# A change to a kernel

A Trainium2 kernel in raw Bass. Each change is traced through the code before it is run; then its result is given, and at the end why.

## The inputs

The reference program's inputs, by name, type and shape:

~~~text
x: float32 [4, 512, 128]
ctx_1024: float32 [4, 32, 128]
g_xattn: float32 [1]
g_ffn: float32 [1]
L0_xattn_qkv_w: float32 [384, 128]
L0_xattn_qkv_b: float32 [384]
L0_xattn_sa_out_w: float32 [128, 128]
L0_xattn_sa_out_b: float32 [128]
L0_xattn_in_proj_w: float32 [384, 128]
L0_xattn_in_proj_b: float32 [384]
L0_xattn_mha_out_w: float32 [128, 128]
L0_xattn_mha_out_b: float32 [128]
L0_xattn_lin1_w: float32 [512, 128]
L0_xattn_lin1_b: float32 [512]
L0_xattn_lin2_w: float32 [128, 512]
L0_xattn_lin2_b: float32 [128]
L0_xattn_ln1_g: float32 [128]
L0_xattn_ln1_b: float32 [128]
L0_xattn_ln2_g: float32 [128]
L0_xattn_ln2_b: float32 [128]
L0_xattn_ln3_g: float32 [128]
L0_xattn_ln3_b: float32 [128]
L0_ffn_w_q: float32 [1024, 128]
L0_ffn_w_k: float32 [256, 128]
L0_ffn_w_v: float32 [256, 128]
L0_ffn_w_o: float32 [128, 1024]
L0_ffn_g1: float32 [128]
L0_ffn_g2: float32 [128]
L0_ffn_w_gate: float32 [8, 128]
L0_ffn_w1: float32 [8, 448, 128]
L0_ffn_w3: float32 [8, 448, 128]
L0_ffn_w2: float32 [8, 128, 448]
~~~

## The kernel

This version passes the check below. Parts that the changes do not touch are left out, as marked.

~~~python
from contextlib import ExitStack
import numpy as np
import concourse.bass as bass
from concourse import mybir
ALU = mybir.AluOpType
ACT = mybir.ActivationFunctionType
AX_X = mybir.AxisListType.X
F32 = mybir.dt.float32
F32R = mybir.dt.float32r
BF16 = mybir.dt.bfloat16
U32 = mybir.dt.uint32
U16 = mybir.dt.uint16
P = 128
B, S, D = 4, 512, 128
# ... lines 15 to 21 left out
H, KVH = 8, 2
REP = H // KVH
E_, FFN = 8, 448
FT = E_ * FFN // P
# ... lines 26 to 31 left out
G = B * H
# ... lines 33 to 72 left out
def block_kernel(nc, x_in, cst_in, pack_in, rows_in, raw0_in, raw1_in, raw2_in, raw3_in, rope_in, mask_in,
                 out, rw_dram):
    with ExitStack() as ctx:
        def sem(name):
            return ctx.enter_context(nc.semaphore(name))
# ... lines 78 to 153 left out
        up_hi = sb(ctx, "up_hi", [P, 4, S], F32R)
        up_lo = sb(ctx, "up_lo", [P, 4, S], F32R)
# ... lines 156 to 163 left out
        up = sb(ctx, "up", [P, 2, S])
        wexp = sb(ctx, "weighted", [P, S])
        bank = [ctx.enter_context(nc.psum_tensor(f"bank{i}", [P, 512], F32)) for i in range(8)]
# ... lines 167 to 215 left out
        q_mm, qcs_s, q_s, qk_s, rowmax_s, exp_s, rinv_s, probs_s, pt_s, pthi_s, ptlo_s, pv_s, o_s = (sem(n) for n in
# ... lines 217 to 226 left out
        gu_s, silu_s, up_s, uphi_s, uplo_s, down_s, comb_e, acc_s, moeT_s, fin_s = (sem(n) for n in
# ... lines 228 to 280 left out
        W2_STEP = G - H - LAG
        def w2_uses(g):
            at = (g - G) * W2_USES // LAG
            return range(at, at + W2_USES // LAG) if g >= G else ()
# ... lines 285 to 305 left out
        def _(sp):
# ... lines 307 to 320 left out
            for b in range(B):
                sp.wait_ge(rwT_s, b + 1)
                sp.dma_start(rw_dram[b], rwT[:, :]).then_inc(rw_stored, 16)
                if b == B - 2:
                    sp.wait_ge(q_mm, 2 * G)
                    sp.wait_ge(rw_stored, 16)
                    sp.dma_start(RWB[:, :, :], rw_dram[0].partition_broadcast(P)).then_inc(rw_loaded, 16)
            with sp.Fori(1, B) as b:
# ... lines 329 to 339 left out
        def _(pe):
# ... lines 341 to 468 left out
            def post_H(b, f):
                pe.wait_ge(o_s, (b + 1) * H)
                misc_free(h_s, 2 * b + f + 1)
                for t in range(NT2):
                    for h in range(H):
                        o = oT[:, (b * H + h) % O_SLOTS, :]
                        ins = pe.matmul(tok(bank[6], t), tok(o, f * NT2 + t), WoT[:, h, :],
                                        start=(h == 0), stop=(h == H - 1))
                ins.then_inc(wo_s, 1)
            def post_T4(b, bk=bank[6]):
                pe.wait_ge(hn_s, b + 1)
                if b < B - 1:
                    misc_free(hnlo_s, b + 1)
                transpose_tiles(bk, lambda t: Z[:, b, t, :]).then_inc(t4_s, 1)
# ... lines 483 to 525 left out
            def probs_T(g, part):
# ... lines 527 to 532 left out
                if part == 2 and g + LAG >= G:
                    pe.wait_ge(exp_s, 3 * G)
# ... lines 535 to 539 left out
            def pv(g):
# ... lines 541 to 546 left out
                if g:
                    pe.wait_ge(o_s, g)
                for kt in range(NT):
                    w = Vint[:, b % 2, kt, h // REP, :]
                    c = slice(PT_AT[kt], PT_AT[kt] + PT_N[kt])
                    dst = bank[7][:, S - PT_N[kt]:S]
                    pe.matmul(dst, w, PTh[:, c], start=(kt == 0), stop=False)
                    ins = pe.matmul(dst, w, PTl[:, c], start=False, stop=(kt == NT - 1))
                ins.then_inc(pv_s, 1)
            def w2_T(n):
                k, upper = divmod(n, 2)
                pe.wait_ge(w2deq_s, -(-(k + 1) * PAIR // W2G))
                if n < 3:
                    pe.wait_ge(exp_s, 3 * G)
                    pe.wait_ge(qcs_s, 2 * G)
                else:
                    pe.wait_ge(w2lo_s, n - 2)
                rows = slice(64, 128) if upper else slice(0, 64)
                for c in range(4):
                    for par in range(2):
                        at = D // 2 + (2 * k + par) * FFN + c * P - (D // 2 if upper else 0)
                        w = 64 if (c == 3 and not upper) else P
                        ins = pe.transpose(w2_bank(n)[0:w, (2 * c + par) * 64:(2 * c + par + 1) * 64],
                                           RAW1[rows, at:at + w], CST[rows, CS["ident"][0] + rows.start:
                                                                      CS["ident"][0] + rows.stop])
                ins.then_inc(w2t_s, 1)
            prep_T3(0)
            pe.wait_ge(x2_s, 2)
            for t in range(NT):
                prep_kv(0, t)
            q_half(0, 0)
            q_half(0, 1)
            for kv in range(KVH):
                prep_kT(0, kv)
            pe.wait_ge(x2_s, B)
            for g in range(G + LAG):
                b, hs = divmod(g, H)
                if g + 1 < G:
                    q_half(g + 1, 0)
                if g >= LAG:
                    probs_T(g - LAG, 0)
                    probs_T(g - LAG, 1)
                if g < G:
                    scores(g, 0, 1)
                if g >= LAG:
                    probs_T(g - LAG, 2)
                if b + 1 < B:
                    if hs == 0:
                        prep_T3(b + 1)
                    elif hs <= 3:
                        prep_kv(b + 1, (0, 2, 3)[hs - 1])
                if g in RWT_AT:
                    post_rwT(RWT_AT.index(g))
                if g < G:
                    scores(g, 1, 2)
                if g + 1 < G:
                    q_half(g + 1, 1)
                if g < G:
                    scores(g, 2, 3)
                if b + 1 < B and hs == 1:
                    prep_kv(b + 1, 1)
                if 1 <= b < B:
                    if hs in (LAG, LAG + 1):
                        post_H(b - 1, hs - LAG)
                    {4: post_T4, 5: post_logits}.get(hs, lambda b_: None)(b - 1)
                if b + 1 < B and hs == H - 1:
                    prep_kT(b + 1, 0)
                if 1 <= b < B and hs == 0:
                    prep_kT(b, 1)
                for n in w2_uses(g):
# ... lines 617 to 624 stand in the diff
                    dst = bank[2 * gu_slot(j) + k][:, :]
                    pe.matmul(dst, w[:, j, :], hnT_hi[:, bass.ds(b, 1), :], start=True, stop=False)
                    ins = pe.matmul(dst, w[:, j, :], hnT_lo[:, bass.ds(b, 1), :], start=False, stop=True)
                ins.then_inc(gu_s, 1)
            def down(b, j):
                k, s = divmod(j, PAIR)
                pe.wait_ge(uplo_s, b * FT + (j + 1))
                jobs = []
                if s <= 3:
                    jobs.append((2 * k, slice(0, P if s < 3 else 64), s == 0, s == 3))
                if s >= 3:
                    jobs.append((2 * k + 1, slice(64 if s == 3 else 0, P), s == 3, s == PAIR - 1))
                for e, rows, first, last in jobs:
                    if first:
                        pe.wait_ge(comb_e, b * E_ + (e - 2 + 1 + EXP_GRANT))
                        if e == 1:
                            pe.wait_ge(fin_s, b + 1)
                    dst = bank[6 + e % 2][:, :]
                    r = j % 4
                    pe.matmul(dst, W2T_hi[rows, j, :], up_hi[rows, r, :], start=first, stop=False)
                    pe.matmul(dst, W2T_hi[rows, j, :], up_lo[rows, r, :], start=False, stop=False)
                    ins = pe.matmul(dst, W2T_lo[rows, j, :], up_hi[rows, r, :], start=False, stop=last)
                ins.then_inc(down_s, 1)
            def moe_T(b):
                pe.wait_ge(acc_s, b * (E_ - 1) + (E_ - 1))
                transpose_tiles(bank[7], lambda t: tok(accT, t)).then_inc(moeT_s, 1)
            pe.wait_ge(w2lo_s, W2_USES)
# ... lines 652 to 663 stand in the diff
                    post_rwT(B - 1, bank[7])
                    pe.wait_ge(rwT_s, B)
            with pe.Fori(1, B) as b:
                for j in range(FT):
                    gate_up(b, j)
                    if j < 3:
                        down(b - 1, FT - 3 + j)
                    else:
                        down(b, j - 3)
                    if j == 5:
                        moe_T(b - 1)
            for j in range(FT - 3, FT):
                down(B - 1, j)
            moe_T(B - 1)
        @block.vector
        def _(dve):
            own = Tally(dve, vec_own)
            def stats(k, b, src, ready=stats_s):
                idx = B * k + b
                for t in range(NT):
                    ins = dve.bn_stats(bnst[:, idx % 2, t, :], src(t))
                own.step(ins)
                own.wait()
                for t in range(NT):
                    ins = dve.bn_aggr(mv[:, idx * NT + t, :], bnst[:, idx % 2, t, :])
                own.step(ins)
                own.wait()
                dve.tensor_scalar(veps[:, idx * NT:(idx + 1) * NT], mv[:, idx * NT:(idx + 1) * NT, 1], EPS, None,
                                  ALU.add).then_inc(ready, 1)
            def normalise(k, b, src):
                idx = B * k + b
                dve.wait_ge(rstd_s, idx + 1)
                dve.wait_ge(stats_s, idx + 1)
                for t in range(NT):
                    c = idx * NT + t
                    ins = dve.tensor_scalar(Z[:, b, t, :], src(t), mv[:, c, 0:1], rstd[:, c:c + 1],
                                            ALU.subtract, ALU.mult)
                ins.then_inc(z_s, 1)
            def layer_norm(k, wait, src, between=lambda b: None):
                for b in range(B + 1):
                    if b < B:
                        wait(b)
                        stats(k, b, lambda t: src(b, t))
                        between(b)
                    if b >= 1:
                        normalise(k, b - 1, lambda t: src(b - 1, t))
            def quant_params(mx, mn, scl, inv, lo, hi, tmp):
                own.wait()
                own.step(dve.tensor_tensor(tmp, mx, mn, ALU.subtract))
                own.wait()
                own.step(dve.tensor_scalar(scl, tmp, 1e-5, 1.0 / QMAX, ALU.max, ALU.mult))
                own.wait()
                own.step(dve.reciprocal(inv, scl))
                own.wait()
                own.step(dve.tensor_tensor(tmp, mn, inv, ALU.mult))
                own.wait()
                own.step(dve.tensor_scalar(lo, tmp, MAGIC, MAGIC - QMAX, ALU.add, ALU.max))
                own.wait()
                own.step(dve.tensor_scalar(hi, lo, MAGIC, QMAX, ALU.min, ALU.add))
                return dve.tensor_scalar(tmp, lo, MAGIC, None, ALU.min)
            def quant_weights(g):
                q0, n = QG[g]
                c = slice(q0, q0 + n)
                dve.wait_ge(raw_s[g], 16)
                own.step(dve.tensor_reduce(qmax[:, c], raw_span(q0, n), AX_X, ALU.max))
                own.step(dve.tensor_reduce(qmin[:, c], raw_span(q0, n), AX_X, ALU.min))
                quant_params(qmax[:, c], qmin[:, c], qscl[:, c], qinv[:, c], qlo[:, c], qhi[:, c], qtmp[:, c])\
                    .then_inc(qpar_s, 1)
# ... lines 732 to 753 left out
            def read_weights_T(u0, n):
                for u in range(u0, u0 + n):
                    kind, dst = wt_dst(u)
                    src = tiles(bank[4 + u % 4])
                    if u == WT_SPLIT:
                        dve.wait_ge(wt_act, wt_read_counts(u)[0])
                        dve.tensor_tensor(dst[1], src, dst[0].bitcast(F32), ALU.subtract).then_inc(wt_dve, 1)
# ... lines 761 to 788 left out
            for b in range(B + 1):
                if b < B:
# ... lines 791 to 796 left out
                    for half in range(2):
                        ins = dve.tensor_tensor(
# ... lines 799 to 801 left out
                            .to_broadcast([P, 2 * XH, NM]), ALU.subtract)
# ... lines 803 to 817 left out
            def after_mlp(b):
# ... lines 819 to 822 left out
                for t in range(NT):
                    c = idx * NT + t
                    ins = dve.scalar_tensor_tensor(tok(qxT[:, b, :], t), tok(bank_of(0, b), t), mv[:, c, 0:1],
                                                   Gt[:, :], ALU.subtract, ALU.mult)
# ... lines 827 to 834 left out
            def norm_x2(b):
                dve.wait_ge(comb_s, b + 1)
                dve.wait_ge(stats4_s, b + 1)
                for t in range(NT):
                    i = b * NT + t
                    ins = dve.tensor_scalar(Z[:, b, t, :], X[:, i, :], mv[:, 4 * B * NT + i, 0:1],
                                            rms_t[:, 0, i:i + 1], ALU.subtract, ALU.mult)
                ins.then_inc(xn_s, 1)
            def prep_T3(b):
                dve.wait_ge(xnhi_s, b + 1)
                dve.scalar_tensor_tensor(xnT_lo[:, b, :], bank[6][:, :], cs("g1"), xnT_hi[:, b, :].bitcast(F32),
                                         ALU.mult, ALU.subtract).then_inc(xnlo_s, 1)
# ... lines 847 to 858 left out
            def w2_lo(n):
                k, upper = divmod(n, 2)
                dve.wait_ge(w2hi_s, n + 1)
                for ins in w2_parts(k, upper, lambda rows, dst, src: dve.tensor_tensor(
                        w2v(W2T_lo, rows, dst), src, w2v(W2T_hi, rows, dst).bitcast(F32), ALU.subtract)):
# ... lines 864 to 896 left out
            def probsT_lo(g, part):
# ... lines 898 to 900 left out
                for kt, at in parts:
# ... lines 902 to 904 left out
                    ins = dve.scalar_tensor_tensor(PTl[:, c:c + w], bank[bk][:, at:at + w],
                                                   kvscl[:, v:v + 1], PTh[:, c:c + w].bitcast(F32),
                                                   ALU.mult, ALU.subtract)
                ins.then_inc(ptlo_s, 1)
            def post_H(b, f):
                dve.wait_ge(wo_s, 2 * b + f + 1)
                dve.wait_ge(hid_s, b + 1)
                hb = Hres[:, b * NT + f * NT2:b * NT + (f + 1) * NT2, :]
                dve.tensor_tensor(hb, tiles(bank[6], NT2), hb, ALU.add).then_inc(h_s, 1)
            def mean_square(b):
                dve.wait_ge(h_s, 2 * b + 2)
                for t in range(NT):
                    i = b * NT + t
                    ins = dve.tensor_tensor_reduce(out=hsq[:, :], in0=Hres[:, i, :], in1=Hres[:, i, :], scale=1.0,
                                                   scalar=0.0, op0=ALU.mult, op1=ALU.add,
                                                   accum_out=rms_t[:, 1, i:i + 1])
                    if t < NT - 1:
                        own.step(ins)
                        own.wait()
                ins.then_inc(hms_s, 1)
            def post_T4(b):
                dve.wait_ge(hnhi_s, b + 1)
                dve.scalar_tensor_tensor(hnT_lo[:, b, :], bank[7 if b == B - 1 else 6][:, :], cs("g2"), hnT_hi[:, b, :].bitcast(F32),
                                         ALU.mult, ALU.subtract).then_inc(hnlo_s, 1)
            def post_logits(b):
# ... lines 930 to 933 left out
                dve.tensor_tensor(Lg[:, 1, :, :], lg, Lg[:, 0, :, 0:1].to_broadcast([P, NT, E_]), ALU.subtract)\
# ... lines 935 to 978 left out
                if b == 0:
                    clip_w3(0)
                    clip_w3(1)
                if 2 <= b <= 3:
                    norm_x2(b - 2)
                if b == B - 1:
                    dve.wait_ge(wt_s, WT_U)
                    prep_T3(0)
            dve.wait_ge(xb_s, B)
            dve.wait_ge(qrot_s, 1)
            for pt in (PTh, PTl):
                dve.memset(pt[:, PT_AT[3]:PT_AT[3] + P].bitcast(F32), 0.0).then_inc(ptz_s, 1)
            prep_kv(0, 0, NT)
            q_cs(0, 0)
            for t in range(NT):
                clip_k(0, t)
            dve.wait_ge(kvclip_s, NT)
            dve.wait_ge(rope_s, 32)
            for t in range(NT2, NT):
                rotate_keys(dve, own, KVY, ROPE, kvscl,
                            EB[:, 2, 0:2 * KVH * P].rearrange("p (a k c) -> p a k c", a=2, c=P), 0, t)\
                    .then_inc(krope_dve, 1)
                dve.wait_ge(krope_dve, t - NT2 + 1)
            q_cs(0, 1)
            for b in range(2, B):
                norm_x2(b)
            for t in range(NT):
                dve.wait_ge(vy_s, t + 1)
                for n in range(KVH, 2 * KVH):
                    c = t * 2 * KVH + n
                    ins = dve.tensor_scalar(KVY[:, t, n, :], KVY[:, t, n, :], kvtmp[:, c:c + 1], kvhi[:, c:c + 1],
                                            ALU.max, ALU.min)
                ins.then_inc(vclip_s, 1)
            for g in range(G + LAG):
                b, hs = divmod(g, H)
                if g + 1 < G:
                    q_cs(g + 1, 0)
                if g >= LAG:
                    probsT_lo(g - LAG, 0)
                    probsT_lo(g - LAG, 1)
                if 1 <= g <= G:
                    inv_sum(g - 1)
                if g >= LAG:
                    probsT_lo(g - LAG, 2)
                if b + 1 < B and hs == 0:
                    prep_T3(b + 1)
                if g < G:
                    row_max(g, 0, 2)
                if g + 1 < G:
                    q_cs(g + 1, 1)
                if g < G:
                    row_max(g, 2, 3)
                if b + 1 < B:
                    for t in {4: (0, 1), 5: (2,), 6: (3,)}.get(hs, ()):
                        clip_k(b + 1, t)
                if 0 <= g - 1 - W2_STEP < FT // W2G:
                    clip_w2(g - 1 - W2_STEP)
                if g in W2_RANGE_AT:
                    reduce_w2(Q_W2 + W2G * W2_RANGE_AT.index(g), W2G)
                if 1 <= b < B:
                    if hs in (LAG, LAG + 1):
                        post_H(b - 1, hs - LAG)
                        if hs > LAG:
                            mean_square(b - 1)
                    {4: post_T4, 5: post_logits}.get(hs, lambda b_: None)(b - 1)
                if g in ROUTE_AT:
                    route(ROUTE_AT.index(g))
                if b + 1 < B and hs in (2, 3):
# ... lines 1047 to 1055 stand in the diff
                k = e // 2
                dve.wait_ge(down_s, b * FT + (k * PAIR + (4 if e % 2 == 0 else PAIR)))
                if e == 0:
                    dve.wait_ge(rw_loaded, b * 16 + 16)
                    if not isinstance(b, int):
                        dve.wait_ge(moeT_s, b)
                    dve.tensor_tensor(accT[:, :], bank[6][:, :], RWB[:, e, :], ALU.mult).then_inc(comb_e, 1)
                    return
                if e > 1 or not isinstance(b, int):
                    dve.wait_ge(acc_s, b * (E_ - 1) + (e - 1))
                dve.tensor_tensor(wexp[:, :], bank[6 + e % 2][:, :], RWB[:, e, :], ALU.mult).then_inc(comb_e, 1)
                dve.wait_ge(comb_e, b * E_ + (e + 1 + EXP_GRANT))
                dve.tensor_tensor(accT[:, :], accT[:, :], wexp[:, :], ALU.add).then_inc(acc_s, 1)
            def final(b):
                dve.wait_ge(moeT_s, b + 1)
                dve.wait_ge(hx_s, b + 1)
                xb = X[:, bass.ds(b * NT, NT), :]
                dve.scalar_tensor_tensor(xb, tiles(bank[7]), tgate[:, 1:2], xb, ALU.mult, ALU.add)\
                   .then_inc(fin_s, 1)
            def step_C(b, j):
                dve.wait_ge(silu_s, b * FT + (j + 1))
                if j >= 2 or not isinstance(b, int):
                    dve.wait_ge(uplo_s, b * FT + (j - 1))
                dve.scalar_tensor_tensor(up[:, j % 2, :], bank[2 * gu_slot(j) + 1][:, :],
                                         qscl[:, Q_W3 + j:Q_W3 + j + 1], sil[:, j % 2, :],
                                         ALU.mult, ALU.mult).then_inc(up_s, 1)
                if j % PAIR == 6:
                    weigh(b, 2 * (j // PAIR))
                if j % PAIR == 2 and j >= PAIR:
# ... lines 1085 to 1097 stand in the diff
                    step_C(b, j)
                    if j == 2:
                        weigh(b - 1, E_ - 1)
                    if j == 5:
                        final(b - 1)
            for e in (E_ - 1,):
                weigh(B - 1, e)
            final(B - 1)
        @block.scalar
        def _(act):
            def scale_weights(g, first=0):
                q0, n = QG[g]
                q0, n = q0 + first, n - first
                act.wait_ge(qpar_s, g + 1)
                for q in range(q0, q0 + n):
                    ins = act.activation(raw_tile(q), raw_tile(q), ACT.Identity, bias=cs("magic"),
                                         scale=qinv[:, q:q + 1])
                ins.then_inc(qy_s, 1)
            def read_weights_T(u0, n):
                for u in range(u0, u0 + n):
                    if not wt_by_act(u):
                        continue
                    kind, dst = wt_dst(u)
                    src = tiles(bank[4 + u % 4])
                    act.wait_ge(wt_s, u + 1)
                    if kind == "int":
                        act.activation(dst, src, ACT.Identity, bias=cs("neg_magic")).then_inc(wt_act, 1)
                    elif kind == "copy":
                        act.activation(dst, src, ACT.Copy).then_inc(wt_act, 1)
                    else:
                        act.activation(dst[0], src, ACT.Copy).then_inc(wt_act, 1)
            act.wait_ge(cst_in_s, 16)
            act.activation(tgate[:, :], cs("gates"), ACT.Tanh).then_inc(tanh_s, 1)
            act.wait_ge(set_mm, 3)
            act.activation(kvx[:, 0, :], bank[6][:, 0:B * NM], ACT.Identity, bias=cs("bk")).then_inc(set_kv, 1)
            act.activation(kvx[:, 1, :], bank[6][:, P:P + B * NM], ACT.Identity, bias=cs("bv")).then_inc(set_kv, 1)
            for b in range(B):
                act.wait_ge(t0_s, b + 1)
                act.activation(tgtT[:, b, :], bank_of(0, b)[:, :], ACT.Copy).then_inc(tgtT_s, 1)
            for b in range(B):
                act.wait_ge(set_vo_mm, b + 1)
                act.activation(VO[:, b, :, :], tiles(bank[7], XHALF), ACT.Copy).then_inc(set_vo, 1)
            scale_weights(0)
            for b in range(B):
                act.wait_ge(t1_s, b + 1)
                act.activation(x1T[:, b, :], bank_of(0, b)[:, :], ACT.Identity, bias=cs("ln1b"),
                               scale=cs("ln1g")).then_inc(x1T_s, 1)
            for b in range(B):
                act.wait_ge(qx_s, b + 1)
                act.activation(qxT[:, b, :], bank_of(1, b)[:, :], ACT.Identity, bias=cs("bq")).then_inc(qxT_s, 1)
            for b in range(B):
                act.activation(x1T[:, b, :], x1T[:, b, :], ACT.Identity, bias=cs("mha_b")).then_inc(x1b_s, 1)
            for b in range(B):
                act.wait_ge(xsub_s, b + 1)
                act.activation(EA[:, b, 0:NT * XM], EA[:, b, 0:NT * XM], ACT.Exp,
                               scale=float(D // XH) ** -0.5).then_inc(xexp_s, 1)
            for b in range(B):
                for j in range(XHALF):
                    act.wait_ge(xat_s, 2 * b + j + 1)
                    act.activation(EA[:, b, NT * XM + j * S:NT * XM + (j + 1) * S], bank_of(j, b)[:, :],
                                   ACT.Copy).then_inc(xatT_s, 1)
            scale_weights(1, FT // 2)
            read_weights_T(0, WU_A)
            for b in range(B):
                act.wait_ge(t2_s, b + 1)
                act.activation(x2T[:, b, :], bank_of(1, b)[:, :], ACT.Identity, bias=cs("ln2b"),
                               scale=cs("ln2g")).then_inc(x2T_s, 1)
            for pair in range(2):
# ... lines 1166 to 1242 left out
            def read_o(g):
                b, h = divmod(g, H)
                act.wait_ge(pv_s, g + 1)
                if g >= O_SLOTS:
                    act.wait_ge(wo_s, 2 * ((g - O_SLOTS) // H + 1))
                act.activation(oT[:, g % O_SLOTS, :], bank[7][:, :], ACT.Copy).then_inc(o_s, 1)
            def post_T4(b):
                act.wait_ge(t4_s, b + 1)
                act.activation(hnT_hi[:, b, :], bank[7 if b == B - 1 else 6][:, :], ACT.Copy, scale=cs("g2")).then_inc(hnhi_s, 1)
            def post_exp(b):
                act.wait_ge(lsub_s, b + 1)
                act.activation(Lg[:, 2, :, :], Lg[:, 1, :, :], ACT.Exp).then_inc(lexp_s, 1)
            def post_rwT(b):
                act.wait_ge(rwt_mm, b + 1)
                if b:
                    act.wait_ge(rw_stored, 16 * b)
                act.activation(rwT[:, :], bank[7 if b == B - 1 else 6][0:E_, :], ACT.Copy).then_inc(rwT_s, 1)
            prep_T3(0)
            for t in range(NT):
                copy_kv(0, t)
            for t in range(NT):
                scale_kv(0, t, 0, KVH)
            for t in range(NT):
                scale_kv(0, t, KVH, 2 * KVH, vy_s)
            for kv in range(KVH):
                prep_kT(0, kv)
            for g in range(G + LAG):
                b, hs = divmod(g, H)
                for part in range(3):
                    if g >= LAG:
                        probsT_hi(g - LAG, part)
                    if part < 2 and 1 <= g <= G:
                        exps(g - 1, part + 1, part + 2)
                if b + 1 < B:
                    if hs == 0:
                        prep_T3(b + 1)
                    elif hs <= 3:
                        copy_kv(b + 1, (0, 2, 3)[hs - 1])
                if g in RWT_AT:
                    post_rwT(RWT_AT.index(g))
                if g < G:
                    exps(g, 0, 1)
                if b + 1 < B and hs == 1:
                    copy_kv(b + 1, 1)
                if 1 <= b < B:
                    {4: post_T4, 5: post_exp}.get(hs, lambda b_: None)(b - 1)
                if b + 1 < B and hs == H - 1:
                    prep_kT(b + 1, 0)
                if 1 <= b < B and hs == 0:
                    prep_kT(b, 1)
                if b + 1 < B:
                    for t in {3: (0, 1), 4: (2,), 5: (3,)}.get(hs, ()):
                        scale_kv(b + 1, t)
                if 0 <= g - W2_STEP < FT // W2G:
                    scale_w2(g - W2_STEP)
                for n in w2_uses(g):
                    w2_hi(n)
                if g >= LAG:
                    read_o(g - LAG)
            act.wait_ge(pv_s, G)
            act.wait_ge(ptlo_s, 3 * G)
            def step_C(b, j):
                act.wait_ge(gu_s, b * FT + (j + 1))
                act.wait_ge(up_s, b * FT + (j - 1 + GU_GRANT))
                act.activation(sil[:, j % 2, :], bank[2 * gu_slot(j)][:, :], ACT.Silu,
                               scale=qscl[:, Q_W1 + j:Q_W1 + j + 1]).then_inc(silu_s, 1)
            def split_hi(b, j):
                act.wait_ge(up_s, b * FT + (j + 1 + GU_GRANT))
                if j >= 4 or not isinstance(b, int):
                    act.wait_ge(down_s, b * FT + (j - 3))
# ... lines 1313 to 1323 stand in the diff
            split_hi(0, FT - 1)
            with act.Fori(1, B) as b:
                for j in range(FT):
                    step_C(b, j)
                    if j:
                        split_hi(b, j - 1)
                split_hi(b, FT - 1)
        @block.gpsimd
        def _(pool):
            own = Tally(pool, pool_own)
            pool.memset(nhalf[:, :], -0.5).then_inc(nhalf_s, 1)
            pool.memset(RAW1[:, 0:D // 2], 0.0).then_inc(nhalf_s, 1)
            pool.memset(brow[:, :], 0.0).then_inc(row0_s, 1)
            pool.memset(ONES0[:, :], 0.0).then_inc(row0_s, 1)
            pool.wait_ge(row0_s, 2)
            pool.memset(ONES0[0:1, :], 1.0).then_inc(row0_s, 1)
            pool.wait_ge(nhalf_s, 2)
            def inv_std(k, b, stats=stats_s, ready=rstd_s, first=0):
                idx = B * k + b
                c = slice(idx * NT, (idx + 1) * NT)
                pool.wait_ge(stats, idx + 1 - first)
                pool.tensor_tensor(rstd[:, c], veps[:, c], nhalf[:, :], ALU.pow).then_inc(ready, 1)
            def dequant(q0, n, ready):
                for q in range(q0, q0 + n):
                    ins = pool.tensor_scalar(raw_tile(q), raw_tile(q), -MAGIC, qscl[:, q:q + 1], ALU.add, ALU.mult)
                ins.then_inc(ready, 1)
            for b in range(B):
                inv_std(0, b)
            def scale(q0, n):
                for q in range(q0, q0 + n):
                    ins = pool.tensor_scalar(raw_tile(q), raw_tile(q), qinv[:, q:q + 1], MAGIC, ALU.mult, ALU.add)
                return ins
            for b in range(B):
                inv_std(1, b)
            for b in range(B):
                pool.wait_ge(xrs_s, b + 1)
                e = EA[:, b, 0:NT * XM].rearrange("p (g m) -> p g m", m=NM)
                pool.tensor_tensor(e, e, xrs[:, b, :].unsqueeze(2).to_broadcast([P, NT * XH, NM]), ALU.mult)\
                    .then_inc(xp_s, 1)
            pool.wait_ge(qclip_s, 1)
            dequant(Q_WKV, NQ0 - H, qdeq_s)
            for b in range(B):
                inv_std(2, b)
                if b == 0:
                    pool.wait_ge(qpar_s, 2)
                if b < B - 1:
                    scale(Q_W1 + 4 * b, 4)
            scale(Q_W1 + 12, FT // 2 - 12).then_inc(qy1_pool, 1)
            pool.wait_ge(gb_s, 2)
            for b in range(B):
                pool.wait_ge(z_s, b + 1)
                xb = X[:, b * NT:(b + 1) * NT, :]
                pool.tensor_tensor(xb, xb, Bt[:, :].unsqueeze(1).to_broadcast([P, NT, D]), ALU.add)\
                    .then_inc(xb_s, 1)
            def rms_scale(b):
                inv_std(4, b, stats4_s, rstd4_s, 4 * B)
                idx = 4 * B + b
                c, i = slice(idx * NT, (idx + 1) * NT), slice(b * NT, (b + 1) * NT)
                r = rstd[:, c]
                pool.wait_ge(rstd4_s, b + 1)
                own.step(pool.tensor_tensor(rms_t[:, 2, i], mv[:, c, 1], r, ALU.mult))
                own.wait()
                own.step(pool.tensor_tensor(rms_t[:, 2, i], rms_t[:, 2, i], r, ALU.mult))
                own.wait()
                own.step(pool.tensor_scalar(rms_t[:, 2, i], rms_t[:, 2, i], 1.0, EPS, ALU.mult, ALU.add))
                own.wait()
                own.step(pool.tensor_tensor(rms_t[:, 3, i], rms_t[:, 2, i], nhalf[:, :], ALU.pow))
                own.wait()
# ... lines 1392 to 1421 left out
            def prep_v(b, t):
                i = b * NT + t
                if b == 0:
                    pool.wait_ge(vclip_s, t + 1)
                else:
                    pool.wait_ge(kvy_s, i + 1)
                    for n in range(KVH, 2 * KVH):
                        c = i * 2 * KVH + n
                        ins = pool.tensor_scalar(KVY[:, t, n, :], KVY[:, t, n, :], kvhi[:, c:c + 1],
                                                 kvtmp[:, c:c + 1], ALU.min, ALU.max)
                    own.step(ins)
                    own.wait()
                if b >= 2 and t == 0:
                    pool.wait_ge(pv_s, H * (b - 1))
                pool.tensor_scalar(Vint[:, b % 2, t, :, :], KVY[:, t, KVH:, :], 1.0, -MAGIC, ALU.mult, ALU.add)\
                    .then_inc(vint_s, 1)
            def q_sum(g):
                pool.wait_ge(qcs_s, 2 * g + 2)
                if g >= 2:
                    pool.wait_ge(qk_s, 3 * (g - 1))
                pool.tensor_tensor(Qr[:, g % 2, :], T1[:, g % 2, :], T2[:, g % 2, :], ALU.add).then_inc(q_s, 1)
            def probs(g):
                pool.wait_ge(rinv_s, g + 1)
                for qt in (3, 2, 0, 1):
                    e = EB[:, g % 3, E_AT[qt]:E_AT[qt] + (qt + 1) * P]
                    ins = pool.tensor_scalar(e, e, rinv[:, g % 4, qt:qt + 1], 1.0, ALU.mult, ALU.mult)
                ins.then_inc(probs_s, 1)
            def post_hn(b):
                i = slice(b * NT, (b + 1) * NT)
                pool.wait_ge(hms_s, b + 1)
                own.step(pool.tensor_scalar(rms_t[:, 5, i], rms_t[:, 1, i], 1.0 / D, EPS, ALU.mult, ALU.add))
                own.wait()
                pool.tensor_tensor(rms_t[:, 1, i], rms_t[:, 5, i], nhalf[:, :], ALU.pow).then_inc(hrms_s, 1)
                pool.wait_ge(hrms_s, b + 1)
                for t in range(NT):
                    n = b * NT + t
                    ins = pool.tensor_scalar(Z[:, b, t, :], Hres[:, n, :], rms_t[:, 1, n:n + 1], 1.0,
                                             ALU.mult, ALU.mult)
                ins.then_inc(hn_s, 1)
                h, xb = Hres[:, i, :], X[:, i, :]
                pool.wait_ge(hn_s, b + 1)
                own.step(pool.tensor_scalar(h, h, tgate[:, 1:2], 1.0, ALU.mult, ALU.mult))
                own.wait()
                pool.tensor_tensor(xb, xb, h, ALU.add).then_inc(hx_s, 1)
            for t in range(NT2):
                prep_k(0, t)
            q_sum(0)
            for g in range(G + 1):
                b, hs = divmod(g, H)
                if g:
                    probs(g - 1)
                if g + 1 < G:
                    q_sum(g + 1)
                if 1 <= b <= B - 1 and hs == LAG + 1:
                    post_hn(b - 1)
                if b + 1 < B:
                    for t in {4: (0, 1), 5: (2,), 6: (3,)}.get(hs, ()):
                        prep_k(b + 1, t)
                if 1 <= b < B and hs == 1:
                    hidden(b - 1)
                if g == G:
                    hidden(B - 1)
                if 0 <= g - 2 - W2_STEP < FT // W2G:
                    pool.wait_ge(w2clip_s, g - 1 - W2_STEP)
                    dequant(Q_W2 + (g - 2 - W2_STEP) * W2G, W2G, w2deq_s)
                if b + 1 < B:
                    for t in {6: (0,), 7: (1, 2)}.get(hs, ()):
                        prep_v(b + 1, t)
                if b < B:
                    for t in range(NT) if g == 0 else (NT - 1,) if hs == 0 else ():
                        prep_v(b, t)
            post_hn(B - 1)
            with pool.Fori(0, B) as b:
                for j in range(FT):
                    pool.wait_ge(uphi_s, b * FT + (j + 1))
                    pool.tensor_tensor(up_lo[:, j % 4, :], up[:, j % 2, :],
                                       up_hi[:, j % 4, :].bitcast(F32), ALU.subtract).then_inc(uplo_s, 1)
def _layout(a):
    f = np.float32
    cat = np.concatenate
    pack = np.zeros((P, PK_W), f)
    inT = a["L0_xattn_in_proj_w"].T
    parts = {
        "wv_nat": a["L0_xattn_qkv_w"][2 * D:3 * D], "sa_outT": a["L0_xattn_sa_out_w"].T,
        "wqT": inT[:, 0:D], "wkT": inT[:, D:2 * D], "wvT": inT[:, 2 * D:], "mha_outT": a["L0_xattn_mha_out_w"].T,
        "memT": a["ctx_1024"].reshape(B * NM, D).T,
        "swap": np.roll(np.eye(P, dtype=f), P // 2, axis=1),
        "ln3g": np.broadcast_to(a["L0_xattn_ln3_g"], (P, D)), "ln3b": np.broadcast_to(a["L0_xattn_ln3_b"], (P, D)),
        "lin1T": a["L0_xattn_lin1_w"].T,
        "lin2T": a["L0_xattn_lin2_w"].T.reshape(FJ, P, D).transpose(1, 0, 2).reshape(P, FJ * D),
    }
    for name, value in parts.items():
        pack[:, PK[name][0]:PK[name][1]] = value
    cst = np.zeros((P, CS_W), f)
    cols = {
        "ident": np.eye(P, dtype=f), "iota8": np.broadcast_to(np.arange(E_, dtype=f), (P, E_)),
        "wgT": a["L0_ffn_w_gate"].T,
        "blk": (np.arange(P)[:, None] // (D // XH) == np.arange(XH)[None, :]).astype(f),
        "bv_sa": a["L0_xattn_qkv_b"][2 * D:, None],
        "bq": a["L0_xattn_in_proj_b"][0:D, None], "bk": a["L0_xattn_in_proj_b"][D:2 * D, None],
        "bv": a["L0_xattn_in_proj_b"][2 * D:, None],
        "ln1g": a["L0_xattn_ln1_g"][:, None], "ln1b": a["L0_xattn_ln1_b"][:, None],
        "ln2g": a["L0_xattn_ln2_g"][:, None], "ln2b": a["L0_xattn_ln2_b"][:, None],
        "lin1b": a["L0_xattn_lin1_b"].reshape(FJ, P).T,
        "g1": a["L0_ffn_g1"][:, None], "g2": a["L0_ffn_g2"][:, None],
        "mha_b": a["L0_xattn_mha_out_b"][:, None], "lin2_b": a["L0_xattn_lin2_b"][:, None],
        "gates": np.broadcast_to(cat([a["g_xattn"], a["g_ffn"]]), (P, 2)),
        "magic": np.full((P, 1), MAGIC, f), "neg_magic": np.full((P, 1), -MAGIC, f),
    }
    for name, value in cols.items():
        cst[:, CS[name][0]:CS[name][1]] = value
    rows = a["L0_xattn_sa_out_b"][None]
    def tiles_of(w):
        return w.reshape(-1, P, D).transpose(1, 0, 2)
    raw0 = cat([tiles_of(a["L0_ffn_w_q"]), tiles_of(a["L0_ffn_w_k"]), tiles_of(a["L0_ffn_w_v"]),
                a["L0_ffn_w_o"].reshape(D, H, D)], axis=1).reshape(P, NQ0 * P)
    raw1 = tiles_of(a["L0_ffn_w1"].reshape(E_ * FFN, D)).reshape(P, FT * P)
    raw2 = tiles_of(a["L0_ffn_w3"].reshape(E_ * FFN, D)).reshape(P, FT * P)
    raw3 = a["L0_ffn_w2"].reshape(NPAIR, 2, D // 2, 2 * FFN).transpose(1, 2, 0, 3).reshape(P, FT * P)
    pos = np.arange(S, dtype=f)
    inv = (f(1.0) / f(1000000.0) ** (np.arange(0, D, 2, dtype=f) / f(D))).astype(f)
    freqs = (pos[:, None] * inv[None, :]).astype(f)
    emb = cat([freqs, freqs], axis=-1)
    cos, sin = np.cos(emb).astype(f), np.sin(emb).astype(f)
    sin[:, 0:D // 2] *= -1
    scale = f(1.0) / f(np.sqrt(D))
    rope = np.stack([(cos * scale).T, (sin * scale).T,
                     cos.reshape(NT, P, D).transpose(1, 0, 2).reshape(P, S),
                     sin.reshape(NT, P, D).transpose(1, 0, 2).reshape(P, S)], axis=1).astype(f)
    mask = cat([np.eye(P, dtype=f), np.triu(np.full((P, P), NEG, f), 1)], axis=1)
    mask = (mask.view(np.uint32) >> 16).astype(np.uint16)
    return {"x": a["x"], "cst": cst, "pack": pack, "rows": rows, "raw0": raw0, "raw1": raw1, "raw2": raw2,
            "raw3": raw3, "rope": rope, "mask": mask}
def kernel(**inputs):
    import concourse.bacc as _bacc
    from concourse import mybir as _mybir
    from concourse.bass_utils import run_bass_kernel_spmd as _run
    nc = _bacc.Bacc("TRN2", target_bir_lowering=False, num_devices=1, dynamic_dma_scratch_size=1024)
    arrays, args = {}, []
    for name, a in _layout({k: np.asarray(v) for k, v in inputs.items()}).items():
        a = np.ascontiguousarray(a)
        arrays[f"in_{name}"] = a
        args.append(nc.dram_tensor(f"in_{name}", a.shape, _mybir.dt.from_np(a.dtype), kind="ExternalInput").ap())
    o = nc.dram_tensor("out_0", (B, S, D), F32, kind="ExternalOutput").ap()
    rw = nc.dram_tensor("routing", (B, E_, S), F32, kind="Internal").ap()
    block_kernel(nc, *args, o, rw)
    r = _run(nc, [arrays], core_ids=[0])
    return r.results[0]["out_0"]
~~~

## The check

Each version is built for the chip and then run in the instruction-level simulator with its race detector on. The run must end, and the outputs must be finite and agree with the reference within bounds. A version can fail by a data race, a semaphore race, a deadlock, NaN or inf, wrong values, a read of memory that it has not written, or a refusal by the build. The simulator fills memory that was never written with NaN and refuses most reads of bytes that still belong to an earlier tile.

## Change 1, to the kernel above

~~~diff
--- before.py
+++ after.py
@@ -617,8 +617,6 @@
                     w2_T(n)
                 if g >= LAG:
                     pv(g - LAG)
-            post_H(B - 1, 0)
-            post_H(B - 1, 1)
             def gate_up(b, j):
                 pe.wait_ge(up_s, b * FT + (gu_last(j) + 1 + GU_GRANT))
                 for k, w in ((0, W1T), (1, W3T)):
@@ -652,12 +650,14 @@
             for j in range(FT):
                 gate_up(0, j)
                 if j == 2:
-                    pe.wait_ge(o_s, G)
-                    post_T4(B - 1, bank[7])
+                    post_H(B - 1, 0)
+                    post_H(B - 1, 1)
                     pe.wait_ge(h_s, 2 * B)
                 if j >= 3:
                     down(0, j - 3)
                 if j == 4:
+                    post_T4(B - 1, bank[7])
+                if j == 5:
                     post_logits(B - 1, bank[7])
                 if j == PAIR + 5:
                     pe.wait_ge(comb_e, 2 + EXP_GRANT)
@@ -1047,9 +1047,6 @@
                     prep_kv(b + 1, 2 * (hs - 2), 2)
                 for n in w2_uses(g):
                     w2_lo(n)
-            post_H(B - 1, 0)
-            post_H(B - 1, 1)
-            mean_square(B - 1)
             dve.sem_inc(up_s, GU_GRANT)
             dve.sem_inc(comb_e, EXP_GRANT)
             def weigh(b, e):
@@ -1085,13 +1082,17 @@
                     weigh(b, 2 * (j // PAIR) - 1)
             for j in range(FT):
                 step_C(0, j)
-                if j == 0:
+                if j == 2:
+                    post_H(B - 1, 0)
+                    post_H(B - 1, 1)
+                    mean_square(B - 1)
+                if j == 4:
                     post_T4(B - 1)
-                if j == 2:
+                if j == 5:
                     post_logits(B - 1)
                     dve.wait_ge(lsub_s, B)
                     dve.sem_inc(fin_s, 1)
-                if j == 3:
+                if j == 7:
                     route(B - 1)
             with dve.Fori(1, B) as b:
                 for j in range(FT):
@@ -1313,11 +1314,11 @@
                 act.activation(up_hi[:, j % 4, :], up[:, j % 2, :], ACT.Copy).then_inc(uphi_s, 1)
             for j in range(FT):
                 step_C(0, j)
-                if j == 0:
-                    post_T4(B - 1)
                 if j:
                     split_hi(0, j - 1)
-                if j == 2:
+                if j == 4:
+                    post_T4(B - 1)
+                if j == 6:
                     post_exp(B - 1)
                 if j == PAIR + 5:
                     post_rwT(B - 1)
~~~

### Trace

1. The diff, hunk by hunk.
   - PE, after the attention loop: `post_H(B - 1, 0)` and `post_H(B - 1, 1)` leave. They touch bank 6, `oT`, `WoT`, `o_s`, `h_s`, `wo_s`.
   - PE, `gate_up(0, j)` loop: both `post_H` calls enter at j == 2, replacing the `o_s` wait and `post_T4`. `post_T4(B - 1, bank[7])` moves to j == 4 and `post_logits` to j == 5.
   - DVE, after the attention loop: two `post_H` and `mean_square(B - 1)` leave, ahead of the grants on `up_s` and `comb_e`. They touch bank 6, `Hres`, `hsq`, `rms_t`, `h_s`, `hms_s`.
   - DVE, `step_C(0, j)` loop: those three enter after j == 2. `post_T4` moves from 0 to 4, `post_logits` with the `fin_s` increment from 2 to 5, and `route` from 3 to 7.
   - ACT: `post_T4(B - 1)` moves from j == 0 to j == 4, after `split_hi`, and `post_exp` from 2 to 6.
   - Pool: no line changes.

2. Bank 6 between `post_H` and `down`. B = 4, H = 8, G = 32. At PE j == 2, `post_H(3, 0)` waits `o_s >= 32` and ends in `wo_s`. Then `post_H(3, 1)` follows, and `pe.wait_ge(h_s, 2 * B)` holds PE until `h_s` is 8. `down(0, 0)` writes bank 6 (e = 0) only at j == 3, after DVE has read both halves. The question whether `down` overwrites unread output closes with that `h_s` wait. The body of `misc_free` is left out; the order of its calls on PE is the same as before.

3. Bank 7 between `post_T4`, `post_logits` and `down`. The first user in `down` is e = 1, at s == 3, so `down(0, 3)` at PE j == 6. It waits `fin_s >= 1`, and DVE raises that with `dve.sem_inc(fin_s, 1)` after `post_logits` and `lsub_s >= 4`. PE's own `post_T4` (j == 4) and `post_logits` (j == 5) stand before it. At the other end, `read_o(31)` reads bank 7 on ACT; PE passed `o_s >= 32` in `post_H` before `post_T4` writes there. Both ends are covered.

4. The removed block also stood between the last attention work and the early grant. `dve.sem_inc(up_s, GU_GRANT)` now comes straight after `w2_lo` and `probsT_lo`. A semaphore increment issued alone is no completion signal for earlier work, as the Trainium skill's PSUM page says of sequencer instructions. Does `gate_up(0, 0)` overtake a DVE read of banks 0 and up? `pe.wait_ge(w2lo_s, W2_USES)` covers the W2 reads, since `w2lo_s` is attached to the work. For `probsT_lo`, the waits at the head of `pv` are left out, so this rests there. Nothing printed shows a fault.

5. Who feeds `mean_square`, and who waits on it? DVE `mean_square(3)` waits `h_s >= 8` and ends with `ins.then_inc(hms_s, 1)`, the fourth increment of `hms_s`. Its consumer is Pool: `post_hn(B - 1)` begins with `pool.wait_ge(hms_s, b + 1)`, that is `hms_s >= 4`. The calls to `post_hn` inside Pool's g loop pass b - 1 for b from 1 to 3, so batches 0 to 2. Batch 3 is the call after the loop, directly before `with pool.Fori(0, B) as b:`.

6. That Fori is where `up_lo` is made: `pool.wait_ge(uphi_s, ...)`, then the subtraction with `.then_inc(uplo_s, 1)`. Pool takes its stream in order, so `uplo_s` stays at 0 until `post_hn(3)` has passed `hms_s >= 4`. No other printed line increments `uplo_s`.

7. DVE's first trips of `step_C(0, j)`:
   - j = 0: waits `silu_s >= 1`. The condition `j >= 2 or not isinstance(b, int)` is false because b is the int 0. It writes `up[:, 0]`, and `up_s` becomes GU_GRANT + 1.
   - j = 1: waits `silu_s >= 2`, no `uplo_s` wait. It writes `up[:, 1]`.
   - j = 2: waits `silu_s >= 3`, then the condition holds and `dve.wait_ge(uplo_s, b * FT + (j - 1))` is `uplo_s >= 1`.
   The moved block is under `if j == 2:` after `step_C(0, j)`, so `post_H(3, 0)`, `post_H(3, 1)` and `mean_square(3)` all stand behind this wait.

8. Can `uplo_s` reach 1 by then? ACT does its share: `split_hi(0, 0)` runs at ACT j == 1 once `up_s` reaches 1 + GU_GRANT, so `uphi_s` is 1. Pool is still at `hms_s >= 4` inside `post_hn(3)`, with `hms_s` at 3. The cycle is:
   - DVE in `step_C(0, 2)` waits `uplo_s >= 1`, which Pool gives only in its Fori.
   - Pool waits `hms_s >= 4`, which DVE gives only in `mean_square(3)`, after `step_C(0, 2)`.
   Before the change `mean_square(3)` preceded every `step_C`, so Pool could enter its Fori. No timing frees the new cycle.

9. State of the others at that point. PE has issued `gate_up(0, 0)` to `gate_up(0, 2)` if the slots allow, then `post_H(3, 0)`. It goes on to wait for `h_s`, which DVE never raises from 6. ACT reaches `split_hi(0, 2)` at the latest, where `act.wait_ge(up_s, 3 + GU_GRANT)` fails because `step_C(0, 2)` never runs. All four engines stop.

10. Remaining places, in brief. ACT's `post_T4(3)` at j == 4 follows `split_hi(0, 3)`, which needs DVE's `step_C(0, 3)`; DVE does that before its own `post_T4` at 4, so this pair would be in order. PE's `post_T4` waits `hn_s >= 4`, given by `post_hn(3)`, another wait behind the same cycle. `down(0, 0)` at PE j == 3 needs `uplo_s >= 1` too. `route(3)` at DVE j == 7 comes after `step_C(0, 7)`; its body is left out.

11. Weighing. The bank 6 and bank 7 moves are ordered by `h_s`, `o_s` and `fin_s`. The early grant shows no printed fault. The cycle between DVE's `uplo_s >= 1` at j == 2 and Pool's `hms_s >= 4` ahead of its loop is certain on every schedule, and it is met before any output. The forecast is a hang.

Verdict before the run: it deadlocks (chance of passing: 3 in 100).

### Result

The version deadlocked.

~~~text
DeadlockException: Deadlock detected!
simulate(): machine quiescent with 49 timeline(s) still parked — deadlock:
  core 0 I-2682: parked on SemWait { wait: SyncWait { sync_type: semaphore, id: 202, ant_name: Some("h_ready"), wait_mode: sem_ge_imm, wait_value: Some(7), wait_reg: None }, receive_overhead_ns: 29 }
  core 0 I-5207: parked on SemWait { wait: SyncWait { sync_type: semaphore, id: 226, ant_name: Some("up_lo_ready"), wait_mode: sem_ge_imm, wait_value: Some(1), wait_reg: None }, receive_overhead_ns: 7 }
  core 0 I-6675: parked on SemWait { wait: SyncWait { sync_type: semaphore, id: 222, ant_name: Some("gate_up_done"), wait_mode: sem_ge_imm, wait_value: Some(4), wait_reg: None }, receive_overhead_ns: 4 }
[cut]
~~~

## Trying a fix

Step 8 found this cycle. DVE's `step_C(0, 2)` is parked at `up_lo_ready` 1, likely PE's `post_H(3, 1)` at `h_ready` 7, and ACT's `step_C(0, 3)` at `gate_up_done` 4. The DVE block must precede `step_C(0, 2)`; placing it after `step_C(0, 1)` suffices.

~~~diff
--- before.py
+++ after.py
@@ -1083,5 +1083,5 @@
             for j in range(FT):
                 step_C(0, j)
-                if j == 2:
+                if j == 1:
                     post_H(B - 1, 0)
                     post_H(B - 1, 1)
~~~

At j == 1 `step_C` has no `uplo_s` wait, and the failed run shows PE past `gate_up(0, 2)` with only two `up_s` steps made. DVE can then raise `h_s` to 8 and `hms_s` to 4, so Pool enters its loop. Later waits up to `fin_s` and `route` trace through. The risk is left-out lines: memory shared by `oT` or `hsq` with `up_hi`, `up` or `sil`, and waits inside `post_logits` or `route`. Chance of passing: 82 in 100.

The patched version passed the check.

The pass confirms that the vector block after `step_C(0, 1)` breaks the cycle; the patched version was not run on a chip. The patch cures the fault and gives up one trip of the block's delay, while PE's calls stay at j == 2. "must precede `step_C(0, 2)`" is too strict as a condition for a cure: by the printed waits, Pool could instead make `up_lo` for j = 0 before `post_hn(B - 1)`. That rests on the left-out memory layout. The forecast's memory-sharing doubt rested on left-out lines.

## Why change 1 failed

The deciding rule is in the code: each engine takes its stream in order, and a wait cannot be met when the work that raises its semaphore stands behind it, directly or through a wait on another engine. Before the change `mean_square(B - 1)` stood ahead of every `step_C`. The Trainium skill's page on debugging hangs lists unsatisfiable waits as a usual cause of a hang, so a chip would hang too (not run).

The trace in hindsight. The trace's forecast was right. Step 8 decided it. One detail in step 9 is false: ACT "reaches `split_hi(0, 2)` at the latest, where `act.wait_ge(up_s, 3 + GU_GRANT)` fails". In trip j = 3 `step_C(0, 3)` comes first and waits `gu_s >= 4`, which PE never gives because it is held before `gate_up(0, 3)`. The message's `h_ready` value of 7 also shows PE held before the explicit wait for 8. Step 2's remark on `misc_free` and step 4's on `probsT_lo` and the head of `pv` rested on left-out lines. The patched version keeps the early grant and the bank 6 and bank 7 work inside the `gate_up(0, j)` loop and passes the check, which settles those doubts for the simulator only.

To carry over. When a block that raises a semaphore is moved later on one engine behind a wait, check what the engine that consumes it has queued after its own wait, and whether the first wait depends on that later work.
